# A change to a kernel

A Trainium2 kernel in Tile. Each change is traced through the code before it is run; then its result is given, and at the end why.

## The inputs

From the reference program:

~~~python
kernel_name = 'mk_sandwich_d1_jaxref_r4_2899e7'
_drawn_inputs = setup_inputs
def setup_inputs(seed: int=0):
    np.random.seed(seed)
    _w = jnp.asarray
    def _L0_attn_setup():
        import jax, jax.numpy as jnp
        import numpy as np
        B, S, DIM, HD = (64, 200, 256, 128)
        BASE = 10000.0
        def _rope(t, cos, sin):
            tr = t[..., 0::2]
            ti = t[..., 1::2]
            rr = tr * cos - ti * sin
            ri = tr * sin + ti * cos
            return jnp.stack([rr, ri], axis=-1).reshape(t.shape)
        key = jax.random.key(seed)
        ks = jax.random.split(key, 5)
        x = jax.random.normal(ks[0], (B, S, DIM), jnp.float32)
        si = DIM ** (-0.5)
        so = HD ** (-0.5)
        wq = jax.random.normal(ks[1], (HD, DIM), jnp.float32) * si
        wk = jax.random.normal(ks[2], (HD, DIM), jnp.float32) * si
        wv = jax.random.normal(ks[3], (HD, DIM), jnp.float32) * si
        wo = jax.random.normal(ks[4], (DIM, HD), jnp.float32) * so
        return {'x': x, 'wq': wq, 'wk': wk, 'wv': wv, 'wo': wo}
    _L0_attn_in = _L0_attn_setup()
    def _L0_ffn_setup():
        import jax, jax.numpy as jnp
        import numpy as np
        EPS = 1e-09
        RMS_EPS = 1e-06
        TOP_K = 2
        LOOPS = 2
        def _rmsnorm(x, w):
            var = jnp.mean(x * x, axis=-1, keepdims=True)
            return x * jax.lax.rsqrt(var + RMS_EPS) * w
        def _swiglu(x, w1, w3, w2):
            h = jax.nn.silu(x @ w1) * (x @ w3)
            return h @ w2
        key = jax.random.key(seed)
        ks = jax.random.split(key, 5)
        B, S, D, F, E = (4, 512, 256, 512, 8)
        z = jax.random.normal(ks[0], (B, S, D), dtype=jnp.float32)
        norm_w = jnp.ones((D,), dtype=jnp.float32)
        router_w = jax.random.normal(ks[1], (D, E), dtype=jnp.float32) * 0.02
        w1 = jax.random.normal(ks[2], (E, D, F), dtype=jnp.float32) * 0.02
        w3 = jax.random.normal(ks[3], (E, D, F), dtype=jnp.float32) * 0.02
        w2 = jax.random.normal(ks[4], (E, F, D), dtype=jnp.float32) * 0.02
        return {'z': z, 'norm_w': norm_w, 'router_w': router_w, 'w1': w1, 'w3': w3, 'w2': w2}
    _L0_ffn_in = _L0_ffn_setup()
    _d = {'L0_attn_x': _L0_attn_in['x'], 'L0_attn_wq': _L0_attn_in['wq'], 'L0_attn_wk': _L0_attn_in['wk'], 'L0_attn_wv': _L0_attn_in['wv'], 'L0_attn_wo': _L0_attn_in['wo'], 'L0_ffn_norm_w': _L0_ffn_in['norm_w'], 'L0_ffn_router_w': _L0_ffn_in['router_w'], 'L0_ffn_w1': _L0_ffn_in['w1'], 'L0_ffn_w3': _L0_ffn_in['w3'], 'L0_ffn_w2': _L0_ffn_in['w2']}
    _x0 = _d['L0_attn_x']
    _d['L0_attn_x'] = jax.random.normal(jax.random.fold_in(jax.random.key(seed), 1), (2, 2048, 256), dtype=_x0.dtype)
    del _x0
    return _d
def setup_inputs(seed=0):
    import zlib
    import numpy as np
    out = dict(_drawn_inputs(seed))
    spreads = {'L0_ffn_norm_w': (1.0, 0.6)}
    factors = {'L0_ffn_router_w': 4.253, 'L0_ffn_w1': 3.705, 'L0_ffn_w3': 3.655, 'L0_ffn_w2': 3.656}
    for name, (base, spread) in spreads.items():
        noise = np.random.default_rng([zlib.crc32(name.encode()), seed]).standard_normal(out[name].shape)
        drawn = base * np.exp(spread * noise) if base else spread * noise
        out[name] = jnp.asarray(drawn.astype(out[name].dtype))
    for name, factor in factors.items():
        out[name] = (out[name] * factor).astype(out[name].dtype)
    return out
~~~

## The kernel

This version passes the check below. Parts that the changes do not touch are left out, as marked.

~~~python
# ... lines 1 to 3 stand in the diff
import concourse.tile as tile
from concourse import mybir
from concourse._compat import with_exitstack
from concourse.masks import make_identity
F32 = mybir.dt.float32
I32 = mybir.dt.int32
AF = mybir.ActivationFunctionType
ALU = mybir.AluOpType
AX = mybir.AxisListType
PSUM = bass.MemoryType.PSUM
DRAM = bass.MemoryType.DRAM
P = 128
G = 4
LN_EPS = 1e-5
RMS_EPS = 1e-6
TOPK_EPS = 1e-9
LOOPS = 2
# ... lines 21 to 38 left out
):
    nc = tc.nc
    ctx.enter_context(tc.manual_schedule())
    B, S, D = x.shape
    HD = wq.shape[0]
    E, _, F = w1.shape
    ND = D // P
    NF = F // P
    TB = G * P
    NT = S // P
    NBS = S // TB
    NB = B * NBS
    SCALE = 1.0 / math.sqrt(HD)
    T = B * NT
    NX = TOP_K * T + E - 1
    SPLIT = NT + 2
    GROUPS = ((0, SPLIT), (SPLIT, T))
    NM = max(t1 - t0 for t0, t1 in GROUPS)
    FULL = TOP_K * SPLIT
# ... lines 58 to 65 stand in the diff
    left = dict(side="left")
    right = dict(side="right")
    const = ctx.enter_context(tc.tile_pool(name="const", bufs=1, **left))
    wpool = ctx.enter_context(tc.tile_pool(name="experts", bufs=1, **left))
    small = ctx.enter_context(tc.tile_pool(name="small", bufs=4, **left))
    dram = ctx.enter_context(tc.tile_pool(name="scratch", bufs=1, space=DRAM))
    bigs = [ctx.enter_context(ExitStack()) for _ in range(B)]
# ... lines 73 to 79 stand in the diff
    ident = const.tile([P, P], F32, name="ident")
    make_identity(nc, ident)
    neg_half = const.tile([P, NM], F32, name="neg_half")
    nc.gpsimd.memset(neg_half, -0.5)
    ones = const.tile([P, max(P, E * NM)], F32, name="ones")
    nc.gpsimd.memset(ones, 1.0)
    before = const.tile([P, P], F32, name="before")
    order = const.tile([P, E, NM], F32, name="order")
# ... lines 88 to 94 stand in the diff
            in_=ones[:, :P],
            pattern=[[1, P]],
            compare_op=ALU.is_gt,
            fill=0.0,
            base=0,
            channel_multiplier=-1,
        )
        for e in range(E):
            nc.gpsimd.memset(order[:, e, :], float(E - e))
            nc.gpsimd.memset(index[:, e : e + 1], float(e))
        for t in range(NM):
# ... lines 106 to 112 stand in the diff
    mvs = const.tile([P, 3, T, 2], F32, name="mvs")
    rds = const.tile([P, 3, T], F32, name="rds")
    yw = const.tile([P, T, E], F32, name="yw")
    xw = const.tile([P, T, E], F32, name="xw")
    raw = const.tile([P, T, E], F32, name="raw")
    wr = const.tile([P, ND, E], F32, name="wr")
    wall = wpool.tile([P, E, WE], F32, name="wall")
    def rsqrt(dst, src, eps):
        n = dst.shape[1]
        v = small.tile([P, G], F32, tag="rs_v", name="rs_v")
        nc.vector.tensor_scalar_add(v[:, :n], src, eps)
        nc.gpsimd.tensor_tensor(dst, v[:, :n], neg_half[:, :n], ALU.pow)
    def ln_stats(src, n, kept=None):
        st = small.tile([P, G, 6], F32, tag="ln_st", name="ln_st")
        if kept is None:
            mv = small.tile([P, G, 2], F32, tag="ln_mv", name="ln_mv")
            rstd = small.tile([P, G], F32, tag="ln_rstd", name="ln_rstd")
        else:
            k, t0 = kept
            mv = mvs[:, k, t0 : t0 + n, :]
            rstd = rds[:, k, t0 : t0 + n]
        for t in range(n):
            nc.vector.bn_stats(st[:, t, :], src[:, t, :])
            nc.vector.bn_aggr(mv[:, t, :], st[:, t, :])
        rsqrt(rstd[:, :n], mv[:, :n, 1], LN_EPS)
        return mv, rstd
    def ln_bias(mv, rstd, n):
        nb = small.tile([P, G], F32, tag="ln_nb", name="ln_nb")
        nc.vector.scalar_tensor_tensor(
            nb[:, :n], mv[:, :n, 0], -1.0, rstd[:, :n], ALU.mult, ALU.mult
        )
        return nb
# ... lines 145 to 160 left out
    def load_blocks(dst, rows, i, n, engines=(nc.sync,) * 4):
# ... lines 162 to 175 left out
            in_=src.rearrange("p (a c d) -> p a c d", a=4, c=n),
        )
    cleared = {}
# ... lines 179 to 218 stand in the diff
            ts = slice(self.t0, self.t0 + n)
            def col(a):
                return a.rearrange("p (t o) -> p t o", o=1).to_broadcast(full)
            def one(tag):
                return rpool.tile([P, NM], F32, tag=tag, name=tag)[:, :n]
            def by_token(tag):
                t = rpool.tile([P, E, NM], F32, tag=tag, name=tag)
                return t.rearrange("p e t -> p (e t)")[:, : n * E].rearrange(
                    "p (t e) -> p t e", e=E
                )
            mx, my, m1 = (mvs[:, k, ts, 0] for k in range(3))
            rx, ry, r1 = (rds[:, k, ts] for k in range(3))
            sd, sh, ms = one("fl_sd"), one("fl_sh"), one("fl_ms")
            acc, tmp = by_token("cum"), by_token("pos")
            nc.vector.tensor_mul(ms, mvs[:, 2, ts, 1], r1)
# ... lines 234 to 297 stand in the diff
            full = [P, E, self.n]
            m = rpool.tile([P, 1, NM], F32, tag=f"{tag}_m", name=f"{tag}_m")[:, :, : self.n]
            km = rpool.tile([P, 1, NM], F32, tag="km", name="km")[:, :, : self.n]
# ... lines 301 to 309 stand in the diff
            full = [P, E, n]
            by_t = "p e t -> p t e"
            s = self.tile_("sco")
            m = rpool.tile([P, 1, NM], F32, tag="lgm", name="lgm")[:, :, :n]
# ... lines 314 to 346 stand in the diff
                cumf, ones[:, : E * n], pc[:, 1, :], 0.0, ALU.mult, ALU.add
            )
            posf = rpool.tile([P, E * NM], F32, tag="pos", name="pos")[:, : E * n]
# ... lines 350 to 362 stand in the diff
            if self.g == 0:
                nc.vector.tensor_scalar_add(rest, num, -float(P))
                nc.vector.tensor_tensor(
                    more, rest.to_broadcast(full), steps[:, :, :n], ALU.is_ge
                )
            else:
# ... lines 369 to 371 left out
                nc.vector.tensor_tensor(
                    more, rest.to_broadcast(full), steps[:, :, :n], ALU.is_gt
                )
            nc.vector.tensor_reduce(tiles[:, :, 0], more, AX.X, ALU.add)
# ... lines 376 to 382 stand in the diff
                    self.over, tiles, -float(P), num, ALU.mult, ALU.add
                )
                nc.vector.tensor_scalar_add(
# ... lines 386 to 393 left out
            else:
# ... lines 395 to 401 left out
                nc.vector.scalar_tensor_tensor(
                    off, shared, float(P), off, ALU.mult, ALU.add
                )
                nc.vector.tensor_scalar(thr, shared, float(P), float(P), ALU.mult, ALU.add)
# ... lines 406 to 418 stand in the diff
                pf = rpool.tile([P, NM], F32, tag="pf", name="pf")[:, :n]
                nc.vector.tensor_reduce(pf, oh.rearrange(by_t), AX.X, ALU.add)
# ... lines 421 to 426 stand in the diff
            w = hi - self.lo
            where = tiles_i[:, self.lo : hi, :]
# ... lines 429 to 433 left out
            else:
                nc.vector.tensor_scalar(
# ... lines 436 to 451 stand in the diff
                )
            nc.vector.tensor_tensor(
                past[:, :, :E],
                self.of,
# ... lines 456 to 476 stand in the diff
                    z[:, :D], z[:, :D], self.rms[:, t : t + 1], nw, ALU.mult, ALU.mult
                )
# ... lines 479 to 485 stand in the diff
                i = nc.gpsimd.indirect_dma_start(
                    out=xs_d[self.loop],
                    out_offset=bass.IndirectOffsetOnAxis(ap=self.rows[k][:, t : t + 1], axis=0),
# ... lines 489 to 491 left out
                nc.gpsimd.memset(small.tile([1, 1], F32, tag="gap", name="gap"), 0.0)
                for other in (f"rows{self.loop}0", f"rows{self.loop}1", f"tiles{self.loop}"):
                    tc.declare_no_dep(i.ins, group=other, reason="other rows")
                tc.add_to_no_dep_group(group, i.ins)
                for j in cleared[self.loop]:
# ... lines 497 to 555 stand in the diff
            self.turn = turns[loop][0 if i < WHOLE else 1]
            self.first = self.second = None
        def load(self, other, engine):
# ... lines 559 to 565 stand in the diff
            loads.append(
                engine.dma_start(
                    out=xw[:, :n, :],
                    in_=rows[self.i * P : (self.i + n) * P, D:].rearrange("(a p) d -> p a d", p=P),
                )
            )
            one = self.i + n <= WHOLE
            for i in loads:
                if one:
                    tc.declare_no_dep(i.ins, group=f"rows{self.loop}1", reason="other rows")
                    tc.add_to_no_dep_group(f"tiles{self.loop}", i.ins)
                for turn in turns[self.loop][: 1 if one else 2]:
                    assert len(turn.scattered) == TOP_K * turn.n
                    for j in turn.scattered:
                        after(i, j)
            for k, job in enumerate((self, other)[:n]):
                job.xb, job.xw = xb[:, k, :], xw[:, k, :]
        def turned(self):
# ... lines 584 to 601 stand in the diff
            )
            p1 = ps_h.tile([P, F], F32, tag="p1", name="p1")
            p3 = ps_h.tile([P, F], F32, tag="p3", name="p3")
# ... lines 605 to 625 left out
        def hidden_back(self):
            gb = fp.tile([P, 2, F], F32, tag="gb", name="gb", bufs=2)
            w = F // 4
            for b in range(4):
                nc.sync.dma_start(
                    out=gb[32 * b : 32 * (b + 1)].rearrange("t k (a d) -> t (k a) d", d=w),
                    in_=self.gd[:, b * w : (b + 1) * w].rearrange("(a t) d -> t a d", t=32),
                )
            self.gb, self.second.gb = gb[:, 0, :], gb[:, 1, :]
        def turn_hidden(self):
            self.gT = fp.tile([P, NF, P], F32, tag="gT", name="gT", bufs=3)
            turn_blocks(self.gT, self.gb)
        def mix(self):
            py = ps_y.tile([P, Z], F32, tag="y", name="py")
            w = Z if self.loop < LOOPS - 1 else D
            for f in range(NF):
                o = 2 * A + f * Z
                nc.tensor.matmul(
                    py[:, :w],
                    lhsT=self.gT[:, f, :],
                    rhs=wall[:, bass.ds(self.e, 1), o : o + w].rearrange("p o d -> p (o d)"),
                    start=(f == 0),
# ... lines 648 to 671 stand in the diff
        jobs[m].second, jobs[m + 1].first = jobs[m + 1], jobs[m]
    def load(m, engine=nc.sync):
        if m < NJ and jobs[m].i % 2 == 0:
            jobs[m].load(jobs[m + 1] if jobs[m].i + 1 < NX else None, engine)
    loaded = 0
    hold = [
        bigs[b].enter_context(tc.tile_pool(name=f"seq{b}", bufs=1, **(left if b else right)))
# ... lines 679 to 682 left out
    with tc.tile_pool(name="proj1", bufs=1, **left) as p1, tc.tile_pool(
        name="proj", bufs=2, **left
    ) as pp, tc.tile_pool(name="proj_t", bufs=3, space=PSUM) as ps_t, tc.tile_pool(
# ... lines 686 to 844 left out
    QG = 2
# ... lines 846 to 848 left out
    with tc.tile_pool(name="prob", bufs=9, **left) as pprob, tc.tile_pool(
        name="probT", bufs=4, **left
    ) as ppt, tc.tile_pool(name="att", bufs=2, **left) as pa, tc.tile_pool(
        name="att_s", bufs=NKC + 1, space=PSUM
    ) as ps_s, tc.tile_pool(name="att_t", bufs=2, space=PSUM) as ps_t, tc.tile_pool(
        name="att_o", bufs=1, space=PSUM
    ) as ps_o:
        sc, nms, s4s, prs, pts, pos, ys = {}, {}, {}, {}, {}, {}, {}
# ... lines 857 to 865 stand in the diff
            yield
            wT = pw.tile([P, ND, NF, 4, 32], F32, tag="wT", name="wT")
# ... lines 868 to 873 left out
            ps = ps_t.tile([P, NF, E], F32, tag="tp", name="tp_e")
# ... lines 875 to 952 left out
        def leave(p):
# ... lines 954 to 964 left out
            for i in range(QG):
                py = ps_o.tile([P, D + E], F32, tag="po", name="py")
                nc.tensor.matmul(
                    py, lhsT=oT[:, i * P : (i + 1) * P], rhs=woT, start=True, stop=True
                )
# ... lines 970 to 977 stand in the diff
                ln_apply(y[:, i, :], y[:, i, :], mv, rstd, i)
            nc.gpsimd.tensor_tensor(xr, xr, y, ALU.add)
            yield
            nc.sync.dma_start(out=x1d[p], in_=xr)
            yield
            mv, rstd = ln_stats(xr, QG, (2, q0))
# ... lines 984 to 995 stand in the diff
                exponents(u - NKC)
            p, a = divmod(u - LEAD, NS)
            if 0 <= p < NP:
                transposes(p, a)
# ... lines 1000 to 1009 stand in the diff
                values(p - 1, NS - 1)
                leaving.append(leave(p - 1))
                next(leaving[-1])
                if p == NP // B:
                    bigs[0].close()
                    rpool = ctx.enter_context(tc.tile_pool(name="route", bufs=1, **right))
                    spool = ctx.enter_context(tc.tile_pool(name="rows", bufs=2, **right))
# ... lines 1017 to 1024 left out
            elif 0 <= p < E and a < NS - 3:
                next(extending)
            if a == 0 and 0 <= p < E:
# ... lines 1028 to 1035 stand in the diff
    ps_h = ctx.enter_context(tc.tile_pool(name="ffn_h", bufs=2, space=PSUM))
    ps_y = ctx.enter_context(tc.tile_pool(name="ffn_y", bufs=2, space=PSUM))
    ps_r = ctx.enter_context(tc.tile_pool(name="ffn_r", bufs=2, space=PSUM))
    credit = 0
    def advance(beside, size):
        nonlocal credit
        credit = min(credit, 0) + size
        while credit > 0:
            credit -= next(beside, credit)
    def slot(m, beside):
# ... lines 1046 to 1057 stand in the diff
            jobs[m + 1].turned()
        if m < NJ:
            jobs[m].hidden()
# ... lines 1061 to 1072 stand in the diff
    for m in range(NJ + LAG + 1):
        if m in plan:
            assert next(beside, None) is None
            beside = plan[m]
        if m + AHEAD in (WHOLE - WHOLE % 2, NX, NX + WHOLE - WHOLE % 2):
            for _ in beside:
# ... lines 1079 to 1086 stand in the diff
        np.arange(0, hd, 2, dtype=np.float32) / np.float32(hd)
    )
    ang = np.zeros((seq, hd // 2), np.float32)
# ... lines 1090 to 1111 left out
    _, seq, _ = inputs["L0_attn_x"].shape
    arrays["rope_cos"], arrays["rope_sin"] = _rope_tables(seq, inputs["L0_attn_wq"].shape[0])
    args = [
        nc.dram_tensor(name, a.shape, mybir.dt.from_np(a.dtype), kind="ExternalInput").ap()
# ... lines 1116 to 1124 left out
~~~

## The check

Each version is built for the chip and then run in the instruction-level simulator with its race detector on. The run must end, and the outputs must be finite and agree with the reference within bounds. A version can fail by a data race, a semaphore race, a deadlock, NaN or inf, wrong values, a read of memory that it has not written, or a refusal by the build. The simulator fills memory that was never written with NaN and refuses most reads of bytes that still belong to an earlier tile. Tile gives a tile its slot at its first write; tiles of one tag take their slots in the order in which the code first writes them, while other ready work may be reordered; a deadlock over slots is found when the kernel is built. The race detector takes semaphore waits and drains, with what follows from them, as order. Queue order serves between TensorE's matmuls and transposes, except in the row-tile case below; on another engine it does not order a compute instruction's write after an earlier compute instruction's read, whatever the distance. It also counts as data races, when nothing orders them, two engines on one PSUM bank and 32-partition quadrant, reads included; two matmuls from different row tiles of one tiling mode into one bank and quadrant; and two Pool instructions in which different Q7 cores both read or both write the same 16 partitions, the cores being counted from each operand's start partition. A wait on an engine's compute instruction covers its earlier compute instructions. Most reads of SBUF or PSUM bytes last written under another tensor's name are refused, padding included.

## Change 1, to the kernel above

~~~diff
--- before.py
+++ after.py
@@ -1,3 +1,4 @@
+import itertools
 import math
 from contextlib import ExitStack
 import concourse.bass as bass
@@ -58,8 +59,7 @@
     WHOLE = FULL - (E - 1)
     Z = D + E
     WE = 2 * ND * F + NF * Z
-    R = D + E + 4
-    C_W, C_ID = D, D + E
+    R = D + 2 * E
     xb = x.rearrange("b s d -> (b s) d").rearrange("(n t p) d -> n p t d", t=G, p=P)
     x2 = x.rearrange("b s d -> (b s) d").rearrange("(n t p) d -> n p t d", t=2, p=P)
     ob = out.rearrange("b s d -> (b s) d").rearrange("(n t p) d -> n p t d", t=2, p=P)
@@ -73,7 +73,11 @@
     x1d = [
         dram.tile([P, 2, D], F32, name=f"x1d{i}", tag=f"x1d{i}") for i in range(T // 2)
     ]
-    zd = dram.tile([T * P + P, Z], F32, name="zd", tag="zd")
+    zd = dram.tile([T * P, D], F32, name="zd", tag="zd")
+    given = [
+        dram.tile([1 + 2 * T * P, Z if l < LOOPS - 1 else D], F32, name=f"given{l}", tag=f"given{l}")
+        for l in range(LOOPS)
+    ]
     def zrows(i):
         return zd[2 * i * P : 2 * (i + 1) * P, :].rearrange("(t p) d -> p t d", p=P)
     xs_d = [dram.tile([NX * P, R], F32, name=f"xs{l}", tag=f"xs{l}") for l in range(LOOPS)]
@@ -88,7 +92,7 @@
     steps = const.tile([P, E, NM], F32, name="steps")
     tiles_i = const.tile([P, NX, E], F32, name="tiles_i")
     index = const.tile([P, E], F32, name="index")
-    token = const.tile([P, T], I32, name="token")
+    place = const.tile([P, T], F32, name="place")
     def constants():
         nc.gpsimd.affine_select(
             out=before,
@@ -106,7 +110,14 @@
             nc.gpsimd.memset(steps[:, :, t], float(t * P))
         for i in range(NX):
             nc.gpsimd.memset(tiles_i[:, i, :], float(i))
-        nc.gpsimd.iota(token, pattern=[[P, T]], base=0, channel_multiplier=1)
+        token = yw.rearrange("p t e -> p (t e)")[:, :T].bitcast(I32)
+        nc.gpsimd.iota(
+            token.rearrange("p (a b) -> p a b", b=2),
+            pattern=[[4 * P, T // 2], [P, 2]],
+            base=1,
+            channel_multiplier=1,
+        )
+        nc.vector.tensor_copy(place, token)
     nw = const.tile([P, D], F32, name="nw")
     csum = const.tile([P, E], F32, name="csum")
     woT = const.tile([P, D + E], F32, name="woT")
@@ -179,40 +190,39 @@
     SYNC = mybir.DependencyInfo(mybir.DependencyClass.Sync, mybir.DependencyReason.DATA)
     def after(i, j):
         tc.add_manual_dep(i.ins, j.ins.name, SYNC, reason="rows by index")
-    SLOT, HALF, THIRD = 6, 3, 2
-    adds = []
+    SLOT, HALF = 12, 6
+    sent = [[] for _ in range(LOOPS)]
     class Turn:
         def __init__(self, loop, g, other=None):
             self.loop, self.g, self.other = loop, g, other
             self.t0, t1 = GROUPS[g]
             self.n = t1 - self.t0
             self.scattered = []
-        def start(self):
-            n = self.n
-            self.lg = rpool.tile([P, E, NM], F32, tag="lg", name="lg")[:, :, :n]
-            self.rms = rpool.tile([P, NM], F32, tag="rms", name="rms", bufs=2)[:, :n]
-            self.z = spool.tile([P, NM, R], F32, tag="z", name="z", bufs=1)[:, :n, :]
+            self.sorting = False
+        def touched(self):
+            return (FULL + E - 1 if self.g == 0 else NX) - 1
+        def rows_(self):
+            self.z = spool.tile([P, NM, R], F32, tag="z", name="z", bufs=1)[:, : self.n, :]
             self.loaded = 0
         def load(self):
             i = self.loaded
             if 2 * i < self.n:
-                w = Z if self.loop else D
-                j = nc.sync.dma_start(
-                    out=self.z[:, 2 * i : 2 * i + 2, :w],
-                    in_=zrows(self.t0 // 2 + i)[:, :, :w],
-                )
-                self.unordered(j, self.touched(0) if self.loop else None)
+                nc.sync.dma_start(
+                    out=self.z[:, 2 * i : 2 * i + 2, :D], in_=zrows(self.t0 // 2 + i)
+                )
                 self.loaded += 1
-        def unordered(self, i, done=None):
-            keep = [] if done is None else [adds[done]]
-            tc.declare_no_dep(i.ins, group="adds", keep=keep, reason="rows of the other group")
-            tc.add_to_no_dep_group("loads", i.ins)
-            if done is not None:
-                tc.add_manual_dep(
-                    i.ins, adds[done].name, SYNC, reason="the last addition to these rows"
-                )
-        def touched(self, loop):
-            return loop * NX + (FULL + E if self.g == 0 else NX) - 1
+        def load_given(self, loop, i, engine):
+            w = given[loop].shape[1]
+            y = fp.tile([P, 4, Z], F32, tag="given", name="given", bufs=3)[:, :, :w]
+            r = 1 + 4 * P * (self.t0 // 2 + i)
+            j = engine.dma_start(
+                out=y, in_=given[loop][r : r + 4 * P, :].rearrange("(a p) d -> p a d", p=P)
+            )
+            tc.declare_no_dep(j.ins, group=f"sent{loop}", reason="rows of the other group")
+            tc.add_to_no_dep_group(f"taken{loop}", j.ins)
+            for k in sent[loop][: self.touched() + 1]:
+                after(j, k)
+            return y
         def first_logits(self):
             n = self.n
             full = [P, n, E]
@@ -234,64 +244,77 @@
             nc.vector.tensor_mul(ms, ms, r1)
             nc.vector.tensor_scalar_add(ms, ms, RMS_EPS)
             nc.gpsimd.tensor_tensor(self.rms, ms, neg_half[:, :n], ALU.pow)
+            yield 3
             nc.vector.scalar_tensor_tensor(
                 sd, mvs[:, 0, ts, 1], LN_EPS, rx, ALU.add, ALU.mult
             )
-            yield THIRD
             nc.vector.tensor_mul(sh, my, ry)
             nc.vector.tensor_tensor(sh, mx, sh, ALU.subtract)
             nc.vector.tensor_tensor(sh, sh, m1, ALU.subtract)
+            yield 3
             nc.vector.tensor_tensor(acc, xw[:, ts, :], col(sd), ALU.mult)
             nc.vector.tensor_tensor(tmp, yw[:, ts, :], col(ry), ALU.mult)
-            yield THIRD
+            yield 3
             nc.vector.tensor_add(acc, acc, tmp)
             nc.vector.tensor_tensor(
                 tmp, csum.rearrange("p (o e) -> p o e", o=1).to_broadcast(full), col(sh), ALU.mult
             )
+            yield 3
             nc.vector.tensor_add(acc, acc, tmp)
             nc.vector.tensor_tensor(raw[:, ts, :], acc, col(r1), ALU.mult)
+            yield HALF
             nc.vector.tensor_tensor(
                 self.lg.rearrange("p e t -> p t e"), raw[:, ts, :], col(self.rms), ALU.mult
             )
+            yield 2
         def logits(self):
             n = self.n
-            for _ in range(3):
+            last = self.loop - 1
+            for _ in range(n // 2):
                 self.load()
+                yield SLOT
+            nc.vector.tensor_copy(self.z[:, :, D:Z], raw[:, self.t0 : self.t0 + n, :])
+            y = {i: self.load_given(last, i, nc.sync) for i in range(2)}
             yield SLOT
-            for i in range(n // 2):
-                self.load()
-                sq = rpool.tile([P, D], F32, tag="sq", name="sq")
-                nc.scalar.activation(
-                    sq, self.z[:, 2 * i, :D], AF.Square, accum_out=self.rms[:, 2 * i : 2 * i + 1]
-                )
-                sq = rpool.tile([P, D], F32, tag="sq2", name="sq2")
-                nc.vector.tensor_tensor_reduce(
-                    out=sq,
-                    in0=self.z[:, 2 * i + 1, :D],
-                    in1=self.z[:, 2 * i + 1, :D],
-                    op0=ALU.mult,
-                    op1=ALU.add,
-                    scale=1.0,
-                    scalar=0.0,
-                    accum_out=self.rms[:, 2 * i + 1 : 2 * i + 2],
-                )
-                yield THIRD
             ms = rpool.tile([P, NM], F32, tag="fl_ms", name="ms")[:, :n]
-            nc.vector.tensor_scalar(ms, self.rms, 1.0 / D, RMS_EPS, ALU.mult, ALU.add)
-            nc.gpsimd.tensor_tensor(self.rms, ms, neg_half[:, :n], ALU.pow)
-            acc = rpool.tile([P, E, NM], F32, tag="pos", name="acc").rearrange(
-                "p e t -> p (e t)"
-            )[:, : n * E].rearrange("p (t e) -> p t e", e=E)
-            nc.vector.tensor_add(
-                acc, self.z[:, :, D:Z], raw[:, self.t0 : self.t0 + n, :]
-            )
-            yield THIRD
+            done = 0
+            for i in range(n // 2 + 4):
+                if i - 4 >= 0 and ((i - 4) % 3 == 2 or i - 4 == n // 2 - 1):
+                    part = slice(done, 2 * (i - 3))
+                    done = part.stop
+                    w = part.stop - part.start
+                    nc.vector.tensor_scalar(
+                        ms[:, part], self.rms[:, part], 1.0 / D, RMS_EPS, ALU.mult, ALU.add
+                    )
+                    nc.gpsimd.tensor_tensor(
+                        self.rms[:, part], ms[:, part], neg_half[:, :w], ALU.pow
+                    )
+                if 0 <= i - 2 < n // 2:
+                    for t in range(2 * i - 4, 2 * i - 2):
+                        sq = rpool.tile([P, D], F32, tag="sq", name="sq")
+                        nc.scalar.activation(
+                            sq, self.z[:, t, :D], AF.Square, accum_out=self.rms[:, t : t + 1]
+                        )
+                    nc.sync.dma_start(
+                        out=zrows(self.t0 // 2 + i - 2), in_=self.z[:, 2 * i - 4 : 2 * i - 2, :D]
+                    )
+                if 0 <= i - 1 < n // 2:
+                    z = self.z[:, 2 * i - 2 : 2 * i, :Z]
+                    nc.gpsimd.tensor_tensor(z, z, y.pop(i - 1)[:, 2:, :], ALU.add)
+                if i < n // 2:
+                    z = self.z[:, 2 * i : 2 * i + 2, :Z]
+                    nc.vector.tensor_tensor(z, z, y[i][:, :2, :], ALU.add)
+                    if i + 2 < n // 2:
+                        y[i + 2] = self.load_given(last, i + 2, nc.sync)
+                yield 4
+            yield 4
             nc.vector.tensor_tensor(
                 self.lg.rearrange("p e t -> p t e"),
-                acc,
+                self.z[:, :, D:Z],
                 self.rms.rearrange("p (t o) -> p t o", o=1).to_broadcast([P, n, E]),
                 ALU.mult,
             )
+            yield 2
         def tile_(self, tag):
             return rpool.tile([P, E, NM], F32, tag=tag, name=tag)[:, :, : self.n]
         def first_of_largest(self, s, tag):
@@ -301,9 +324,11 @@
             oh = self.tile_(f"{tag}_oh")
             nc.vector.tensor_reduce(m[:, 0, :], s.rearrange("p e t -> p t e"), AX.X, ALU.max)
             nc.vector.tensor_tensor(oh, s, m.to_broadcast(full), ALU.is_equal)
+            yield 3
             nc.vector.tensor_mul(oh, oh, order[:, :, : self.n])
             nc.vector.tensor_reduce(km[:, 0, :], oh.rearrange("p e t -> p t e"), AX.X, ALU.max)
             nc.vector.tensor_tensor(oh, oh, km.to_broadcast(full), ALU.is_equal)
+            yield 4
             return m, oh
         def route(self, pool, tag):
             n = self.n
@@ -314,33 +339,43 @@
             nc.vector.tensor_reduce(m[:, 0, :], self.lg.rearrange(by_t), AX.X, ALU.max)
             nc.vector.tensor_tensor(s, self.lg, m.to_broadcast(full), ALU.subtract)
             nc.scalar.activation(s, s, AF.Exp)
-            yield THIRD
+            yield HALF
             nc.vector.tensor_reduce(m[:, 0, :], s.rearrange(by_t), AX.X, ALU.add)
             nc.vector.reciprocal(m, m)
             nc.vector.tensor_tensor(s, s, m.to_broadcast(full), ALU.mult)
-            m1, oh1 = self.first_of_largest(s, "t1")
-            yield THIRD
+            yield 4
+            m1, oh1 = yield from self.first_of_largest(s, "t1")
             s2 = self.tile_("sco2")
             nc.vector.scalar_tensor_tensor(s2, oh1, -2.0, s, ALU.mult, ALU.add)
-            m2, oh2 = self.first_of_largest(s2, "t2")
+            m2, oh2 = yield from self.first_of_largest(s2, "t2")
             ch = rpool.tile([P, E * NM], F32, tag="ch", name="ch")[:, : E * n]
             nc.vector.tensor_add(ch.rearrange("p (e t) -> p e t", e=E), oh1, oh2)
-            yield THIRD
-            pc = pool.tile([P, 2, E * NM], F32, tag=tag, name="pc")[:, :, : E * n]
-            nc.tensor.matmul(pc[:, 0, :], lhsT=before, rhs=ch, start=True, stop=True)
-            nc.tensor.matmul(pc[:, 1, :], lhsT=ones[:, :P], rhs=ch, start=True, stop=True)
             den = rpool.tile([P, 1, NM], F32, tag="den", name="den")[:, :, :n]
             nc.vector.tensor_add(den, m1, m2)
             nc.vector.tensor_scalar_add(den, den, TOPK_EPS)
             nc.vector.reciprocal(den, den)
+            yield HALF
+            pc = pool.tile([P, 2, E * NM], F32, tag=tag, name="pc")[:, :, : E * n]
+            nc.tensor.matmul(pc[:, 0, :], lhsT=before, rhs=ch, start=True, stop=True)
+            nc.tensor.matmul(pc[:, 1, :], lhsT=ones[:, :P], rhs=ch, start=True, stop=True)
             nc.vector.tensor_tensor(s, s, ch.rearrange("p (e t) -> p e t", e=E), ALU.mult)
             nc.vector.tensor_tensor(
-                self.z[:, :, D:Z],
+                self.z[:, :, D : D + E],
                 s.rearrange(by_t),
                 den.rearrange("p o t -> p t o").to_broadcast([P, n, E]),
                 ALU.mult,
             )
-            yield THIRD
+            nc.vector.scalar_tensor_tensor(
+                self.z[:, :, D + E :],
+                oh2.rearrange(by_t),
+                float(2 * P),
+                place[:, self.t0 : self.t0 + n]
+                .rearrange("p (t o) -> p t o", o=1)
+                .to_broadcast([P, n, E]),
+                ALU.mult,
+                ALU.add,
+            )
+            yield HALF
             cumf = rpool.tile([P, E * NM], F32, tag="cum", name="cum")[:, : E * n]
             cum = cumf.rearrange("p (e t) -> p e t", e=E)
             nc.vector.tensor_tensor_scan(
@@ -350,13 +385,14 @@
             pos = posf.rearrange("p (e t) -> p e t", e=E)
             nc.vector.tensor_tensor(posf, cumf, pc[:, 1, :], ALU.subtract)
             nc.vector.tensor_tensor(posf, posf, pc[:, 0, :], ALU.add)
+            yield 4
             def small_(tag):
                 return rpool.tile([P, E, 1], F32, tag=tag, name=tag)
             first, num = small_("first"), small_("num")
             nc.vector.memset(first[:, 0:1, 0], 0.0)
             nc.vector.tensor_copy(first[:, 1:, 0], cum[:, : E - 1, n - 1])
             nc.vector.tensor_tensor(num[:, :, 0], cum[:, :, n - 1], first[:, :, 0], ALU.subtract)
-            yield THIRD
+            yield 4
             more, tiles = self.tile_("sco2"), small_("tiles")
             end, off, thr, to = small_("end"), small_("off"), small_("thr"), small_("to")
             rest = small_("rest")
@@ -376,7 +412,7 @@
             nc.vector.tensor_tensor_scan(
                 end[:, :, 0], ones[:, :E], tiles[:, :, 0], 0.0, ALU.mult, ALU.add
             )
-            yield THIRD
+            yield 4
             if self.g == 0:
                 self.over, self.shared = small_("over"), small_("shared")
                 nc.vector.scalar_tensor_tensor(
@@ -406,13 +442,13 @@
                 nc.vector.tensor_tensor(to, end, tiles, ALU.subtract)
                 nc.vector.tensor_scalar_mul(to, to, float(P))
             nc.vector.tensor_tensor(to, to, thr, ALU.subtract)
-            yield THIRD
+            yield 4
             ge = self.tile_("cum")
             nc.vector.tensor_tensor(pos, pos, off.to_broadcast(full), ALU.add)
             nc.vector.tensor_tensor(ge, pos, thr.to_broadcast(full), ALU.is_ge)
             nc.vector.tensor_tensor(ge, ge, to.to_broadcast(full), ALU.mult)
             nc.vector.tensor_add(pos, pos, ge)
-            yield THIRD
+            yield 4
             self.rows = []
             for k, oh in enumerate((oh1, oh2)):
                 nc.vector.tensor_mul(oh, oh, pos)
@@ -421,6 +457,7 @@
                 pi = rpool.tile([P, NM], I32, tag=f"row{k}", name=f"row{k}", bufs=2)
                 nc.vector.tensor_copy(pi[:, :n], pf)
                 self.rows.append(pi)
+                yield 4
             self.end = end
         def tables(self):
             self.lo, hi = (0, FULL) if self.g == 0 else (WHOLE, NX)
@@ -436,16 +473,16 @@
                     past[:, :, 0:1], where[:, :, 0:1], self.other.shared[:, E - 1], None, ALU.is_gt
                 )
             nc.vector.tensor_tensor(past[:, :, 1:], where, spread_(self.end), ALU.is_ge)
-            yield THIRD
+            yield 4
             self.of = rpool.tile([P, w, E], F32, tag=f"of{self.g}", name="of")
             nc.vector.tensor_tensor(self.of, past[:, :, :E], past[:, :, 1:], ALU.subtract)
-            yield THIRD
+            yield 4
             if self.g == 1:
                 nc.vector.tensor_tensor(
                     past[:, :, :E], where, spread_(self.other.shared), ALU.is_equal
                 )
                 nc.vector.tensor_add(self.of, self.of, past[:, :, :E])
-                yield THIRD
+                yield 4
                 both = FULL - WHOLE
                 nc.vector.tensor_add(
                     self.of[:, :both], self.of[:, :both], self.other.of[:, WHOLE:]
@@ -456,21 +493,15 @@
                 index.rearrange("p (o e) -> p o e", o=1).to_broadcast([P, w, E]),
                 ALU.mult,
             )
-            yield THIRD
+            yield 4
             ef = rpool.tile([P, NX], F32, tag="ef", name="ef")[:, :w]
             nc.vector.tensor_reduce(ef, past[:, :, :E], AX.X, ALU.add)
             self.expert = rpool.tile([P, w], I32, tag=f"expert{self.g}", name="expert")
             nc.vector.tensor_copy(self.expert, ef)
-            yield THIRD
+            yield 4
         def sort(self):
-            nc.vector.tensor_copy(
-                self.z[:, :, Z:].bitcast(I32),
-                token[:, self.t0 : self.t0 + self.n]
-                .rearrange("p (t o) -> p t o", o=1)
-                .to_broadcast([P, self.n, R - Z]),
-            )
             tables = self.tables()
-            yield THIRD
+            self.sorting = True
             for t in range(self.n):
                 z = self.z[:, t, :]
                 nc.vector.scalar_tensor_tensor(
@@ -479,7 +510,7 @@
                 self.scatter(t, z)
                 next(tables, None)
                 yield HALF
-            assert next(tables, True)
+            assert next(tables, None) is None
         def scatter(self, t, row):
             group = f"rows{self.loop}{self.g}"
             for k in range(2):
@@ -497,59 +528,103 @@
                     after(i, j)
                 self.scattered.append(i)
         def before(self, pool, tag):
-            self.start()
+            n = self.n
+            self.rows_()
+            self.lg = rpool.tile([P, E, NM], F32, tag="lg", name="lg")[:, :, :n]
+            self.rms = rpool.tile([P, NM], F32, tag="rms", name="rms", bufs=2)[:, :n]
             if self.loop == 0:
-                for part in self.first_logits():
-                    self.load()
-                    self.load()
-                    yield part
+                yield from self.first_logits()
             else:
                 yield from self.logits()
             for part in self.route(pool, tag):
                 self.load()
                 yield part
             yield from self.sort()
+        def out_(self, i, z, x1, mv, rstd, engine):
+            nb = ln_bias(mv, rstd, 2)
+            to = self.z[:, 2 * i : 2 * i + 2, :D]
+            for t in range(2):
+                nc.scalar.activation(
+                    to[:, t, :],
+                    z[:, t, :],
+                    AF.Identity,
+                    bias=nb[:, t : t + 1],
+                    scale=rstd[:, t : t + 1],
+                )
+            yield
+            nc.vector.tensor_tensor(to, to, x1, ALU.add)
+            yield
+            engine.dma_start(out=ob[self.t0 // 2 + i], in_=to)
+            yield
+        def load_x1(self, i):
+            x1 = fp.tile([P, 2, D], F32, tag="x1", name="x1", bufs=5)
+            nc.scalar.dma_start(out=x1, in_=x1d[self.t0 // 2 + i])
+            return x1
         def finish(self):
-            work = {}
             n = self.n // 2
-            for i in range(n + 6):
-                j = i - 5
-                if j >= 0 and j in work:
-                    nc.scalar.dma_start(out=ob[self.t0 // 2 + j], in_=work.pop(j)[0])
-                j = i - 4
-                if j >= 0 and j in work:
-                    z, x1, mv, rstd = work[j]
-                    nc.vector.tensor_tensor(z, z, x1, ALU.add)
-                j = i - 3
-                if j in work:
-                    z, x1, mv, rstd = work[j]
-                    nb = ln_bias(mv, rstd, 2)
-                    for t in range(2):
-                        nc.scalar.activation(
-                            z[:, t, :],
-                            z[:, t, :],
-                            AF.Identity,
-                            bias=nb[:, t : t + 1],
-                            scale=rstd[:, t : t + 1],
+            y, x1, ends = {}, {}, []
+            for h in range(2 * n + 8):
+                for end in list(ends):
+                    if next(end, True):
+                        ends.remove(end)
+                i, odd = divmod(h - 4, 2)
+                if not odd and 0 <= i < n:
+                    z = self.z[:, 2 * i : 2 * i + 2, :D]
+                    ends.append(
+                        self.out_(i, z, x1.pop(i), *ln_stats(z, 2), nc.scalar)
+                    )
+                i, odd = divmod(h - 3, 2)
+                if not odd and 0 <= i < n:
+                    z = self.z[:, 2 * i : 2 * i + 2, :D]
+                    nc.gpsimd.tensor_tensor(z, z, y.pop(i)[:, 2:, :], ALU.add)
+                i, odd = divmod(h - 2, 2)
+                if not odd and 0 <= i < n:
+                    z = self.z[:, 2 * i : 2 * i + 2, :D]
+                    nc.vector.tensor_tensor(z, z, y[i][:, :2, :], ALU.add)
+                    x1[i] = self.load_x1(i)
+                i, odd = divmod(h, 2)
+                if not odd and i < n:
+                    y[i] = self.load_given(LOOPS - 1, i, nc.sync)
+                yield HALF
+            assert not ends
+        def fetch(self):
+            self.rows_()
+            for _ in range(self.n // 2):
+                self.load()
+                yield SLOT
+        def last(self):
+            n = self.n // 2
+            y, x1, got, ends = {}, {}, {}, []
+            engines = (nc.sync, nc.scalar)
+            for i in range(n + 7):
+                for end in list(ends):
+                    if next(end, True):
+                        ends.remove(end)
+                if i - 2 in got:
+                    z = got.pop(i - 2)
+                    ends.append(
+                        self.out_(i - 2, z, x1.pop(i - 2), *ln_stats(z, 2), engines[i % 2])
+                    )
+                if i - 1 in y:
+                    ps = ps_h.tile([P, 2, D], F32, tag=("p1", "p3")[i % 2], name="sum")
+                    parts = y.pop(i - 1)
+                    z = self.z[:, 2 * i - 2 : 2 * i, :D]
+                    for k, part in enumerate((z, parts[:, :2, :], parts[:, 2:, :])):
+                        nc.tensor.matmul(
+                            ps, lhsT=ident, rhs=part, start=(k == 0), stop=(k == 2)
                         )
-                j = i - 2
-                if j in work:
-                    work[j] = (*work[j], *ln_stats(work[j][0], 2))
+                    got[i - 1] = ps
                 if i < n:
-                    z = fp.tile([P, 2, D], F32, tag="zf", name="zf", bufs=6)
-                    j = nc.sync.dma_start(out=z, in_=zrows(self.t0 // 2 + i)[:, :, :D])
-                    self.unordered(j, self.touched(LOOPS - 1))
-                    x1 = fp.tile([P, 2, D], F32, tag="x1", name="x1", bufs=5)
-                    nc.scalar.dma_start(out=x1, in_=x1d[self.t0 // 2 + i])
-                    work[i] = z, x1
-                yield SLOT
+                    y[i] = self.load_given(LOOPS - 1, i, engines[i % 2])
+                    x1[i] = self.load_x1(i)
+            assert not ends
     turns = []
     for loop in range(LOOPS):
         first = Turn(loop, 0)
         turns.append((first, Turn(loop, 1, first)))
     A = ND * F
     AHEAD = 3
-    LAG = 5
+    LAG = 4
     class Job:
         def __init__(self, loop, i):
             self.loop, self.i = loop, i
@@ -559,7 +634,7 @@
             n = 1 if other is None else 2
             rows = xs_d[self.loop]
             xb = spool.tile([P, 2, D], F32, tag="xb", name="xb", bufs=3)
-            xw = spool.tile([P, 2, R - D], F32, tag="xw", name="xw", bufs=9)
+            xw = spool.tile([P, 2, R - D], F32, tag="xw", name="xw", bufs=5)
             loads = load_blocks(
                 xb[:, :n, :].rearrange("p a d -> p (a d)"), rows, self.i, n, (engine,) * 4
             )
@@ -584,18 +659,19 @@
             self.xT = fp.tile([P, ND, P], F32, tag="xT", name="xT", bufs=4)
             turn_blocks(self.xT, self.xb)
         def weights(self):
-            self.w = small.tile([P, 1], F32, tag="w", name="w", bufs=4)
-            pick = small.tile([P, E], F32, tag="pick", name="pick")
-            nc.vector.tensor_tensor_reduce(
-                out=pick,
-                in0=self.xw[:, :E],
-                in1=self.turn.of[:, self.i - self.turn.lo, :],
-                op0=ALU.mult,
-                op1=ALU.add,
-                scale=1.0,
-                scalar=0.0,
-                accum_out=self.w,
-            )
+            turn = self.turn
+            of = turn.of[:, self.i - turn.lo : self.i - turn.lo + 1, :]
+            pick = small.tile([P, 2, E], F32, tag="pick", name="pick")
+            nc.vector.tensor_tensor(
+                pick,
+                self.xw.rearrange("p (k e) -> p k e", k=2),
+                of.to_broadcast([P, 2, E]),
+                ALU.mult,
+            )
+            self.w = small.tile([P, 2], F32, tag="w", name="w")
+            nc.vector.tensor_reduce(self.w, pick, AX.X, ALU.add)
+            self.to = small.tile([P, 1], I32, tag="to", name="to", bufs=6)
+            nc.vector.tensor_copy(self.to, self.w[:, 1:])
         def hidden(self):
             self.e = nc.tensor.value_load(
                 self.turn.expert[0:1, self.i - self.turn.lo : self.i - self.turn.lo + 1], min_val=0, max_val=E - 1
@@ -648,24 +724,21 @@
                     stop=(f == NF - 1),
                 )
             self.py = py[:, :w]
-        def add(self):
-            y = fp.tile([P, Z], F32, tag="y", name="y", bufs=5)
+        def give(self):
             w = self.py.shape[1]
-            if w < Z:
-                nc.gpsimd.memset(y[:, w:], 0.0)
-            nc.scalar.mul(y[:, :w], self.py, self.w)
+            y = fp.tile([P, Z], F32, tag="y", name="y", bufs=4)[:, :w]
+            nc.scalar.mul(y, self.py, self.w[:, :1])
             i = nc.gpsimd.indirect_dma_start(
-                out=zd,
-                out_offset=bass.IndirectOffsetOnAxis(
-                    ap=self.xw[:, E : E + 1].bitcast(I32), axis=0
-                ),
+                out=given[self.loop],
+                out_offset=bass.IndirectOffsetOnAxis(ap=self.to, axis=0),
                 in_=y,
                 in_offset=None,
-                compute_op=ALU.add,
-            )
-            tc.declare_no_dep(i.ins, group="loads", reason="rows that no tile adds to until then")
-            tc.add_to_no_dep_group("adds", i.ins)
-            adds.append(i.ins)
+            )
+            nc.gpsimd.memset(small.tile([1, 1], F32, tag="gap", name="gap"), 0.0)
+            for other in (f"sent{self.loop}", f"taken{self.loop}"):
+                tc.declare_no_dep(i.ins, group=other, reason="other rows")
+            tc.add_to_no_dep_group(f"sent{self.loop}", i.ins)
+            sent[self.loop].append(i)
     jobs = [Job(l, i) for l in range(LOOPS) for i in range(NX)]
     NJ = len(jobs)
     for m in range(0, NJ, 2):
@@ -857,9 +930,6 @@
         pw = bigs[0].enter_context(tc.tile_pool(name="turned", bufs=1, **right))
         zero = pa.tile([P, 1, R], F32, name="zero", bufs=1)
         nc.vector.memset(zero, 0.0)
-        nc.gpsimd.iota(
-            zero[:, :, C_ID].bitcast(I32), pattern=[[0, 1]], base=T * P, channel_multiplier=1
-        )
         def extend(e):
             wb = pw.tile([P, NF, D], F32, tag="wb", name="wb")
             load_blocks(wb.rearrange("p a d -> p (a d)"), w2[e], 0, NF)
@@ -970,8 +1040,7 @@
                 nc.scalar.mul(y[:, i, :], py, rs[:, i : i + 1])
                 yield
             nc.vector.tensor_copy(yw[:, q0 : q0 + QG, :], y[:, :, D:])
-            nc.gpsimd.memset(y[:, :, D:], 0.0)
-            rows, y = y, y[:, :, :D]
+            y = y[:, :, :D]
             mv, rstd = ln_stats(y, QG, (1, q0))
             yield
             for i in range(QG):
@@ -984,12 +1053,13 @@
             yield
             for i in range(QG):
                 ln_apply(y[:, i, :], xr[:, i, :], mv, rstd, i)
-            nc.sync.dma_start(out=zrows(p), in_=rows)
+            nc.sync.dma_start(out=zrows(p), in_=y)
             yield
         WHEN = {3: (0, 1), 4: (2, 3), 5: (4,), 6: (5,), 7: (6,)}
         leaving = []
         rpool = spool = None
         first = turns[0][0].before(ps_t, "tp")
+        credit = 0
         ROUTED = SPLIT // QG
         for u in range(NS * (NP + 1) + LEAD + 2):
             if 0 <= u - NKC < NS * NP:
@@ -1000,10 +1070,16 @@
             for gen in list(leaving):
                 if next(gen, True):
                     leaving.remove(gen)
-            if (p, a) >= (ROUTED + 1, 1) and next(first, None) is None:
-                if loaded < 6:
-                    load(loaded)
-                    loaded += 1
+            if (p, a) >= (ROUTED + 1, 1):
+                credit = min(credit, 0) + (HALF if turns[0][0].sorting else 4)
+                while credit > 0:
+                    took = next(first, None)
+                    if took is None:
+                        if loaded < 6:
+                            load(loaded)
+                            loaded += 1
+                        break
+                    credit -= took
             if u < NS * NP:
                 score(u)
             if a == 0 and 0 < p <= NP:
@@ -1028,8 +1104,6 @@
                 l, half = divmod(p, E // LOOPS)
                 w = -(-NX // (E // LOOPS))
                 clear(l, half * w, min(NX, (half + 1) * w))
-                if p == 0:
-                    nc.sync.dma_start(out=zd[T * P :, :], in_=zero[:, 0, :Z])
         assert not leaving and next(first, None) is None and loaded == 6
     bigs[1].close()
     fp = ctx.enter_context(tc.tile_pool(name="ffn", bufs=2, **right))
@@ -1046,12 +1120,10 @@
         if 0 <= m - 1 < NJ:
             jobs[m - 1].gate()
         if 0 <= m - LAG - 1:
-            jobs[m - LAG - 1].add()
+            jobs[m - LAG - 1].give()
         advance(beside, HALF)
-        if 0 <= m - 3 < NJ and (m - 3) % 2 == 0:
-            jobs[m - 3].hidden_back()
-        if 0 <= m - 4 < NJ:
-            jobs[m - 4].turn_hidden()
+        if 0 <= m - LAG < NJ:
+            jobs[m - LAG].turn_hidden()
         if m + AHEAD >= loaded:
             load(m + AHEAD)
         if m + 1 < NJ:
@@ -1061,12 +1133,18 @@
         if 0 <= m - LAG < NJ:
             jobs[m - LAG].weights()
             jobs[m - LAG].mix()
+        if m % 2 == 0 and 0 <= m - 2 < NJ:
+            jobs[m - 2].hidden_back()
         advance(beside, HALF)
+    (a0, b0), (a1, b1) = turns
+    begin = LAG + 2
     plan = {
-        0: turns[0][1].before(ps_r, "r"),
-        turns[1][0].touched(0) + LAG + 2: turns[1][0].before(ps_r, "r"),
-        turns[1][1].touched(0) + LAG + 2: turns[1][1].before(ps_r, "r"),
-        turns[1][0].touched(1) + LAG + 2: turns[1][0].finish(),
+        0: b0.before(ps_r, "r"),
+        a0.touched() + begin - a1.n // 2: a1.before(ps_r, "r"),
+        NX - 1 + begin - b1.n // 2: b1.before(ps_r, "r"),
+        NX + a1.touched() + begin - a1.n // 2: itertools.chain(
+            a1.fetch(), a1.finish(), b1.fetch()
+        ),
     }
     beside = iter(())
     jobs[0].turned()
@@ -1079,8 +1157,7 @@
                 pass
         slot(m, beside)
     assert next(beside, None) is None
-    for _ in turns[1][1].finish():
-        pass
+    b1.last()
 def _rope_tables(seq, hd):
     import numpy as np
     inv_freq = np.float32(1.0) / np.float32(10000.0) ** (
~~~

### Trace

1. The hunks, in order.
- `R = D + 2 * E` = 272; `zd` shrinks to `[T * P, D]`; new DRAM `given[0]` (width 264) and `given[1]` (256), 8193 rows each.
- `token` becomes an I32 view of `yw`, copied into F32 `place`.
- SLOT, HALF = 12, 6; `load_given` (tag "given", 3 slots), groups "sent" and "taken".
- `logits` adds given rows, rewrites `zrows`; `route` writes `z[:, :, D + E :]`.
- `out_`, `finish`, `fetch`, `last` (matmuls into PSUM tags "p1", "p3").
- LAG 4, "xw" 5 slots, `weights` builds `to`, `give` scatters without accumulation.
- `zero` loses its iota; `leave` stores 256 columns; credit pacing; new `plan`.

2. Constants. D 256, E 8, NT 16, T 32, NX 71, SPLIT 18, group sizes 18 and 14, FULL 36, WHOLE 29, NJ 142. TOP_K is 2 by `for k in range(2)`. `touched` gives 42 and 70.

3. Indices. The iota gives tile 2a+b, partition p, the value 1+512a+128b+p; `oh2` times 256 adds the second choice. `load_given` reads from `r = 1 + 4 * P * (...)` four blocks of 128: blocks 0–1 first choices, 2–3 second choices, matching `y[:, :2, :]` and `y[:, 2:, :]`. Largest row 1+7680+128+127+256 = 8192, the last of 8193, exact in fp32. The I32 view writes bytes of `yw` under that name, and `leave` overwrites them after the copy's read, an ordinary tracked dependency.

4. Padding rows. `zero` is all 0.0, so a cleared row picks index 0 and weight 0. Many partitions scatter to row 0. The Trainium skill, "DMA: Bandwidth & Descriptors", states that a repeated scatter index keeps one writer's data. Reads start at row 1, so the value is never used. Successive scatters also meet on row 0 and carry `declare_no_dep` against "sent". `to` is set in slot j+4 and used in slot j+5; six slots suffice. "xw" for the pair j, j+1 is loaded in slot j−3 and last read in slot j+5, where pairs j, j+2, j+4, j+6, j+8 are live: five, and the load of j+10 comes in slot j+7.

5. Does `touched` cover group 0? It drops from job 43 to job 42. Group 0's tables cover the tiles below FULL, and its overflow goes to `shared` tiles. The lines computing `shared` are left out. At most E−1 tiles beyond 36 would end at index 42; `sent[loop][: self.touched() + 1]` includes it.

6. Is `sent` complete when `load_given` is traced? `give` of job j is in slot j+5, before the first `advance`. Each slot grants 12 credits; a `yield SLOT` spends a whole slot, since the second half finds credit −6+6 = 0. `a1.before` starts at 42+6−9 = 39; nine loads fill slots 39–47; `load_given` comes in slot 48; job 42 gave in slot 47. `b1.before` starts at 70+6−7 = 69, loads 69–75, reads in 76; job 70 gave in 75. The chain starts at 71+42+6−9 = 110, `fetch` 110–118, `finish` reads in 119; job 113 gave in 118. `last` follows job 141's give in slot 146. Each margin is one slot.

7. Do generators end before the next plan entry? Credits: `route` 6+4+7+7+6+6+4×5+8 = 64; `sort` 6n; `first_logits` 20; `logits` after its loads 12+4(n/2+4)+6.
- `b0`: 20+64+84 = 168, 14 slots, done before the drain at m = 25.
- `a1`: 70+64+108 = 242 from slot 48; slots 48–67 give 240, and m = 68 (`m + AHEAD` = NX) drains it. `b1` starts at 69.
- `b1`: 62+64+84 = 210 from 76, done by 94; drain at 96.
- Chain: `finish` 26×6 = 156, slots 119–131; `b1.fetch` 132–138; the loop ends at 146.
- `a0` in attention: the line defining NS is left out; `WHEN` uses a up to 7. With NS 8, NP 16, about 57 steps run from (10, 1). 84 credits at 4 take about 21, 108 at 6 take 18, six loads 6: 45.
`tables` has at most five yields against 14 or 18 trips, so its assert holds.

8. The single "z" slot. `a1.rows_` in slot 39 follows `b0`'s scatters (by 25); `b1` at 69 follows the drain at 68; `a1.fetch` at 110 follows 96; `b1.fetch` follows `finish`'s last store, since `ends` for i = 8 opens at h = 20 and closes at h = 24. In loop 0, `route` yields 14 times with `self.load()` each, enough for nine loads. Columns D:Z are written by the `raw` copy before the adds; D+E onward by `route` before the scatter.

9. Tag "given", 3 slots. `logits` trip 0: y0, y1 live, y2 loaded. Trip 1: `y.pop(0)` is read by GpSimd first, then y3 is loaded into its slot. Trip 8 loads nothing. `finish`: y_i loaded at h = 2i, last read at 2i+3; two live. "x1": loaded at 2i+2, read at 2i+6, before that trip's own load; two of five. In `last`, x1_j is loaded in trip j and read in trip j+4, before that trip's own load: four live, then five after release. No cycle forms.

10. `rms` parts, n = 18: trips 6, 9, 12 give slices 0:6, 6:12, 12:18; pair 2's squares come in trip 4, pair 8's in trip 10. For n = 14: trips 6, 9, 10 give 0:6, 6:12, 12:14; pair 6 squares in trip 8. All columns are covered once. The stored `zrows` holds z plus loop 0's output, which `fetch` reloads; the squares and store precede `sort`'s scaling.

11. Pool neighbours. In `logits`, the `pow` on `self.rms` and the add on `z` can be adjacent; all operands start at partition 0, so each core keeps its own 16 partitions. The one-partition "gap" memset after `give` also starts at partition 0. The removed memsets of `y[:, w:]` ordered only columns no longer sent.

12. `last`. `ps` is 2×256 fp32 = 2048 bytes, one bank, the size of the F-wide tags. `rhs` moves 512 columns with steps 272 or 264 in the middle dimension, fp32 from SBUF; `start=(k == 0)` opens the group. Tile j is written in trip j+1, read by `bn_stats` in j+2 and by ScalarE in j+3; its tag recurs in j+3 and j+5, so two slots hold. ScalarE's read depends on `nb` and `rstd`, which follow VectorE's reads of the bank, so the engines do not collide. `to` overwrites `z` only after the activation's input, itself produced by the matmul that read `z`.

13. Space. "given" takes 3×4224 = 12672 bytes; "zf" frees 12288 and "y" 1056; `z` grows 18×16 = 288. The net change is near zero.

14. Pipeline. `hidden_back` of the pair j, j+1 ends slot j+2, after `gate` of j+1 opened that slot; `turn_hidden` follows in j+4 and j+5; the next-but-one "gb" comes at j+6.

15. Weighing. No step produced a certain fault. The riskiest new access is the `load_given` read of rows scattered by index; `after(j, k)` over `sent[loop][: self.touched() + 1]` orders it, with the slot counts of step 6. Possible but unshown: a race on row 0 between unordered scatters, then a missed tile from the reduced `touched`. The forecast is a pass.

Verdict before the run: it passes the check (chance of passing: 66 in 100).

### Result

The version failed with a data race.

~~~text
RaceCondition: Single-core race (core 0)
WRITE(given0_85) without proper synchronization with prior op WRITE(given0_85) that updates DMASW3_49 to 224, but this WRITE only waited on DMASW3_49 >= 208. Both are SDMA packets (numbered per (queue, engine) ring, over the whole run, in the order their producers registered them): prior is packets on SWDGE queue 0 (qPoolDynamic) engines 8,9,10,11,12,13,14,15 (#107 on engine 0); current is packets on SWDGE queue 0 (qPoolDynamic) engines 8,9,10,11,12,13,14,15 (#110 on engine 0): the two DMAs spray these bytes over their engines differently (or the simulator does not know which engine moves whic [cut]
Prior Instruction I-6798 :  PL DMACopy wait:S[Activation_49]>=431 out=[dt.float32@given0_85_set:[[264, 8193], [1, 264]]] in=[dt.float32@y_6794_set:[[264, 128], [1, 264]], dt.int32@to_6784_set:[[1, 128], [1, 1]], R[Pool_last_index_6796]] queue=qPoolDynamic mode=Copy oob_is_err=True cce_op=AluOpType.bypass single_packet=False ant_dge_precooked=False  update:S[DMASW3_49]+=16
Current Instruction I-6992 :  PL DMACopy wait:S[Activation_49]>=445 out=[dt.float32@given0_85_set:[[264, 8193], [1, 264]]] in=[dt.float32@y_6988_set:[[264, 128], [1, 264]], dt.int32@to_6963_set:[[1, 128], [1, 1]], R[Pool_last_index_6990]] queue=qPoolDynamic mode=Copy oob_is_err=True cce_op=AluOpType.bypass single_packet=False ant_dge_precooked=False  update:S[DMASW6_49]+=16
~~~

## Trying a fix

Steps 4 and 15 found it. I-6798 and I-6992 are two `give` scatters into `given0_85`; the likely meeting place is row 0. The later waits for DMASW3_49 >= 208, while the earlier raises it to 224. `declare_no_dep` against "sent" must go; the message is cut.

~~~diff
--- before.py
+++ after.py
@@ -736,6 +736,5 @@
             )
             nc.gpsimd.memset(small.tile([1, 1], F32, tag="gap", name="gap"), 0.0)
-            for other in (f"sent{self.loop}", f"taken{self.loop}"):
-                tc.declare_no_dep(i.ins, group=other, reason="other rows")
+            tc.declare_no_dep(i.ins, group=f"taken{self.loop}", reason="other rows")
             tc.add_to_no_dep_group(f"sent{self.loop}", i.ins)
             sent[self.loop].append(i)
~~~

Each `give` now keeps its tracked write order after the previous one, as the former additions did, so scatters meeting on row 0 wait for full completion. Buffers and space are unchanged, and reads still wait for `sent` through 42 or 70. The risks are repeated row 0 inside one scatter, a manual wait inside the exempt group, and a later fault not yet reached. The same ordering pattern passed before, which favours a pass. Chance of passing: 75 in 100.

The patched version failed with a data race.

~~~text
RaceCondition: Single-core race (core 0)
READ(given1_86) without proper synchronization with prior op WRITE(given1_86) that updates DMASW0_49 to 544, but this READ only waited on DMASW0_49 >= 528. Both are SDMA packets (numbered per (queue, engine) ring, over the whole run, in the order their producers registered them): prior is packet #264 on SWDGE queue 0 (qPoolDynamic) engine 0; current is packets on HWDGE queue of SP (qSPDynamicHW) engines 0,1,2,3,4,5,6,7,8,9,10,11,12,13,14,15 (#1076 on engine 0): different DMA queues, and nothing but a waited semaphore orders packets across queues. Remedy: wait the earlier DMA's semaphore before [cut]
[cut]
~~~

### A second try, on top of the first

The first fault is gone; another, hidden behind it, shows. With 64 row scatters and 71 gives per loop, packet #264 is job 65's `give` in loop 1, whose DMASW0_49 count becomes 544. The SP read of `given1_86` is very likely `last`'s `load_given`, traced after every give; it waited only for 528. `after(j, k)` names that give, yet `declare_no_dep` against "sent" exempts the same pair, and its wait evidently got lost. The removed `unordered` paired its manual edge with `keep`; elsewhere printed manual edges point outside the declared group. Loop 0 likely escaped through y-slot waits. The change's exemption set this off. A repair must make reads wait for their gives; tracking them does that at every `load_given` call. The message is cut.

~~~diff
--- before.py
+++ after.py
@@ -219,5 +219,4 @@
                 out=y, in_=given[loop][r : r + 4 * P, :].rearrange("(a p) d -> p a d", p=P)
             )
-            tc.declare_no_dep(j.ins, group=f"sent{loop}", reason="rows of the other group")
             tc.add_to_no_dep_group(f"taken{loop}", j.ins)
             for k in sent[loop][: self.touched() + 1]:
~~~

Without the exemption each read of `given` follows the gives traced before it, and step 6 puts every needed give earlier. The first patch chains those gives, so the newest completion covers the older ones. Later gives stay exempt from earlier reads, whose rows differ. No buffer or space changes, and no wait points forward in the code. What remains is the unproved reading of the lost edge and faults in `last` or outputs not yet reached. Chance of passing: 80 in 100.

The patched version passed the check.

The run confirms, in the simulator and not on a chip, that the two patches together suffice; neither a lost manual edge nor the second patch alone was tested. They add more order than needed: gives lose their overlap, and reads also wait for gives traced past `touched`. "must go" is false: padding rows that no two unordered gives share would also end the first race. "reads still wait for `sent` through 42 or 70" was contradicted by the second run.

## Why change 1 failed

The first message does not print the row; real rows have distinct indices from 1 up, so by the code the shared row can only be row 0. Cleared rows are all zero, so each padding partition gets index 0 in `self.to`. The removed iota had given the partitions distinct dump rows, but the same ones in every job; what kept those additions apart was their tracked order.

The deciding rule is the check's: unordered writes to the same bytes are a race, read or not. The Trainium skill, "DMA: Bandwidth & Descriptors", agrees that a shared queue does not order the writes of two DMAs, and that a wait on the first one's completion semaphore does. Before the change no `declare_no_dep` stood among the members of "adds", so its scatters stayed ordered.

The second fault falls under the same page's rule for a DMA that reads what an earlier one wrote. Formerly `keep` and a manual edge named the same addition; the change left only the edge. That the exemption cancelled it fits the runs but is not isolated.

The contested row 0 is never read, so by the code only the checker objects to the first race. The second concerns rows that are summed, and unordered it could give stale values on a chip.

The trace in hindsight. Step 4 found the first fault and left it open: "Successive scatters also meet on row 0 and carry `declare_no_dep` against "sent"." It had just noted "the value is never used" and moved on to slot counts, as if an unread row could not fail. A collision needs only two jobs with padding fewer than four apart, and 71 tiles hold 64 tiles of real rows, so at least seven jobs have padding. Step 15's "No step produced a certain fault" is therefore false: this race belonged first, not under "Possible but unshown".

Step 15 also says of the `load_given` read that `after(j, k)` "orders it". The second run contradicts that. Step 6 counted when gives are traced, which says nothing of whether a wait is emitted. The warning was in the diff: the removed `unordered` passed `keep` beside its manual edge, and `load_given` dropped it.

Step 8 miscounts: `route` yields 15 times, not 14, without consequence. Step 9 miscounts too: in `last` four "x1" tiles are live before and after the release and the next load, never five, and the five slots hold either way. The reduced `touched` is not tested by the patched version, whose reads also follow the later gives traced before them.

To carry over. When a change declares indexed scatters independent of each other, work out the index that padding rows receive. If several DMAs send them to one dump row, the declaration is false, and the writes race unless something else orders them, even though nothing reads that row. When a read is exempted from a group and a manual edge names members of that group, do not count the edge as a wait without evidence; look for what the earlier code kept beside it.
